# A change to a kernel

A Trainium2 kernel in raw Bass. Each change is traced through the code before it is run; then its result is given, and at the end why.

## The inputs

From the reference program:

~~~python
kernel_name = 'mk_prb_d1_jaxref_r8_c0c512'
~~~

The reference program's inputs, by name, type and shape:

~~~text
L0_attn_hidden_states: float32 [2, 512, 512]
L0_attn_qkv_w: float32 [12288, 512]
L0_attn_out_w: float32 [512, 4096]
L0_attn_gate_w: float32 [4096, 512]
L0_attn_norm_w: float32 [4096]
L0_ffn_W_base: float32 [512, 512]
L0_ffn_b_base: float32 [512]
L0_ffn_W_router: float32 [8, 512]
L0_ffn_A: float32 [8, 16, 512]
L0_ffn_B: float32 [8, 512, 16]
~~~

## The kernel

This version passes the check below. Parts that the changes do not touch are left out, as marked.

~~~python
from contextlib import ExitStack
import concourse.bass as bass
from concourse import mybir
F32 = mybir.dt.float32
F32R = mybir.dt.float32r
ALU = mybir.AluOpType
ACT = mybir.ActivationFunctionType
AX = mybir.AxisListType
P = 128
BATCH, SEQ, HID = 2, 512, 512
HEADS, D = 32, 128
KC = HID // P
TB = SEQ // P
NTB = BATCH * TB
GH = 2
GROUPS = HEADS // GH
STEPS = GH * BATCH
EXPERTS, RANK, TOP_K = 8, 16, 2
ER = EXPERTS * RANK
LORA_SCALING = 32 / RANK
EPS = 1e-5
V_AT = (1, 1 + TB)
PROJ = 3 * STEPS + NTB
PROJ0 = (0, 3 + TB, 2 * (3 + TB), 2 * (3 + TB) + 3)
SPLIT = TB - 1
P_LEN = tuple(SEQ - P * j for j in range(TB))
P_AT = tuple(sum(P_LEN[:j]) for j in range(TB))
P_COLS = sum(P_LEN[:SPLIT])
ORDER = (3, 0, 1, 2)
FIRST_CHUNKS = 5
CONSTS = 5
RAW_SLOTS = 5
GROUP_CHUNKS = 10
SLOPES = tuple(2.0 ** (-8.0 / HEADS * (h + 1)) * (1.0 - 1 / (32 - 1 + 1e-5) + 1e-5) for h in range(HEADS))
def at_least(eng, sem, value):
    if isinstance(value, int) and value <= 0:
        return
    eng.wait_ge(sem, value)
def build(nc, x, w_chunks, norm_w, a_router, b_base, slopes, out):
# ... lines 40 to 42 left out
    with ctx:
        def sb(name, shape, dt=F32):
            return ctx.enter_context(nc.sbuf_tensor(name, shape, dt))
        def bank(name):
            return ctx.enter_context(nc.psum_tensor(name, [P, 512], F32))
        def sem(name):
            return ctx.enter_context(nc.semaphore(name))
        xhi = sb("xhi", [P, KC, BATCH * SEQ], F32R)
        xlo = sb("xlo", [P, KC, BATCH * SEQ], F32R)
        acc = sb("acc", [P, NTB, HID])
        decay = sb("decay", [P, HEADS, 2 * P])
        table = sb("table", [P, SEQ])
        raw = sb("raw", [P, RAW_SLOTS, 512])
# ... lines 56 to 61 left out
        qf = sb("qf", [P, SEQ])
        kf = sb("kf", [P, SEQ])
# ... lines 64 to 71 left out
        pf = sb("pf", [P, sum(P_LEN)])
        p_hi = sb("p_hi", [P, P_COLS], F32R)
        p_lo = sb("p_lo", [P, P_COLS], F32R)
        tanh_g = sb("tanh_g", [P, SEQ])
# ... lines 76 to 79 left out
        sum_sq = sb("sum_sq", [P, BATCH, SEQ])
        ident = sb("ident", [P, P])
        ones = sb("ones", [P, 1])
        slope = sb("slope", [P, HEADS])
        far = sb("far", [P, 2, HEADS])
        norm = sb("norm", [P, HEADS])
        half_norm = sb("half_norm", [P, HEADS])
# ... lines 87 to 89 left out
        rs = sb("rs", [P, 4, NTB])
        diff = square[:, 0:2 * P]
        free = decay[:, :, :].rearrange("p h n -> p (h n)")
        taken = [0]
        def take(*shape):
            n = 1
            for d in shape:
                n *= d
            part = free[:, taken[0]:taken[0] + n]
            taken[0] += n
            if len(shape) == 1:
                return part
            names = "abc"[:len(shape)]
            sizes = {k: d for k, d in zip(names, shape)}
            return part.rearrange(f"p ({' '.join(names)}) -> p {' '.join(names)}", **sizes)
        x_again = take(NTB, HID)
        ar = take(KC, ER + EXPERTS)
        base_b = take(HID)
        h_keep = take(NTB, ER)
        sm = [take(NTB, EXPERTS) for _ in range(8)]
        sm1 = [take(NTB) for _ in range(8)]
        xf = [qf, kf]
        hw_hi = g_hi[0:2]
        hw_lo = g_lo[0:2]
        proj = [bank(f"proj{i}") for i in range(2)]
        score = [bank(f"score{i}") for i in range(3)]
        att = bank("att")
        outp = [bank(f"outp{i}") for i in range(2)]
        S = {j: score[i % 3][:, 0:P_LEN[j]] for i, j in enumerate(ORDER)}
        ffn = [(proj + outp + [att])[t % 5] for t in range(NTB)]
        x_in = [sem(f"x_in{t}") for t in range(NTB)]
        slope_in = sem("slope_in")
        raw_in = [sem(f"raw_in{i}") for i in range(RAW_SLOTS)]
        norm_in = sem("norm_in")
        again_in = sem("again_in")
        consts = sem("consts")
        diff_made = sem("diff_made")
        decay_made = sem("decay_made")
        ln = sem("ln")
        pow_ready = sem("pow_ready")
        pow_done = sem("pow_done")
        xn_ready = sem("xn_ready")
        turned = sem("turned")
        xhi_done = sem("xhi_done")
        xlo_done = sem("xlo_done")
        acc_zero = sem("acc_zero")
        whi_done = sem("whi_done")
        wlo_done = sem("wlo_done")
        proj_ready = sem("proj_ready")
        proj_free = sem("proj_free")
# ... lines 140 to 142 left out
        klo_done = sem("klo_done")
        vhi_done = sem("vhi_done")
        vlo_done = sem("vlo_done")
        gate_done = sem("gate_done")
        table_done = sem("table_done")
        scores_ready = sem("scores_ready")
        masked = sem("masked")
        phi_done = sem("phi_done")
        plo_done = sem("plo_done")
        att_ready = sem("att_ready")
        gated_done = sem("gated_done")
# ... lines 154 to 158 left out
        acc_done = sem("acc_done")
        late_in = sem("late_in")
        xf_done = sem("xf_done")
        h_ready = sem("h_ready")
        h_read = sem("h_read")
# ... lines 164 to 175 left out
        def chunk(kind, i, c):
            hi, lo = {"qkg": (qkg_hi[i], qkg_lo[i]), "v": (wv_hi, wv_lo), "o": (wo_hi, wo_lo)}[kind]
            return hi[:, c, :], lo[:, c, :]
        def first_weights():
            return [chunk("qkg", 0, 0), chunk("v", 0, 0), chunk("v", 0, 1), chunk("qkg", 0, 1), chunk("qkg", 0, 2)]
        def weights():
            return [chunk("qkg", 1, 0), chunk("qkg", 1, 1), chunk("qkg", 1, 2), chunk("o", 0, 0), chunk("o", 0, 1),
                    chunk("qkg", 0, 0), chunk("v", 0, 0), chunk("qkg", 0, 1), chunk("qkg", 0, 2), chunk("v", 0, 1)]
        CHUNKS_OF_STEP = (2, 2, 3, 3)
        def slot_bank(s, k):
            return (PROJ0[s] + k) % 2
        block = ctx.enter_context(nc.Block())
        @block.sync
        def _(sp):
            def load(q, slot):
                sp.dma_start(raw[:, slot, :], w_chunks[bass.ds(q, 1)].rearrange("a p n -> (a p) n")).then_inc(raw_in[slot], 16)
            for t in range(NTB):
                sp.dma_start(acc[:, t, :], x_tok[:, t, :]).then_inc(x_in[t], 16)
                if t == TB - 1:
                    load(0, 0)
            for q in range(1, FIRST_CHUNKS):
                load(q, q)
            with sp.Fori(0, GROUPS) as g:
                for c in range(GROUP_CHUNKS):
                    sp.wait_ge(wlo_done, GROUP_CHUNKS * g + c + 1)
                    load(GROUP_CHUNKS * g + FIRST_CHUNKS + c, c % RAW_SLOTS)
            sp.wait_ge(table_done, 3 * HEADS)
            sp.dma_start(ar, a_router).then_inc(late_in, 16)
            sp.dma_start(base_b, b_base.rearrange("(a h) -> a h", a=1).to_broadcast([P, HID])).then_inc(again_in, 16)
            sp.dma_start(x_again, x_tok).then_inc(again_in, 16)
            for t in range(NTB):
                sp.wait_ge(result_done, t + 1)
                sp.dma_start(out_tok[:, t, :], acc[:, t, :]).then_inc(stored, 16)
            sp.wait_ge(stored, 16 * NTB)
        @block.gpsimd
        def _(pool):
            pool.iota(tanh_g[:, 0:2 * P].bitcast(mybir.dt.int32), pattern=[[-1, 2 * P]], base=0,
                      channel_multiplier=1).then_inc(diff_made, 1)
            pool.wait_ge(diff_made, 1)
            pool.tensor_copy(diff, tanh_g[:, 0:2 * P].bitcast(mybir.dt.int32)).then_inc(diff_made, 1)
            pool.wait_ge(diff_made, 2)
            pool.affine_select(out=diff, in_=diff, compare_op=ALU.is_ge, fill=-1e6, base=0,
                               pattern=[[1, 2 * P]], channel_multiplier=-1).then_inc(diff_made, 1)
            pool.memset(ident[:], 0.0).then_inc(consts, 1)
            pool.wait_ge(consts, 1)
            pool.affine_select(out=ident[:], in_=ident[:], compare_op=ALU.not_equal, fill=1.0, base=0,
                               pattern=[[-1, P]], channel_multiplier=1).then_inc(consts, 1)
            pool.memset(minus_half[:], -0.5).then_inc(consts, 1)
            pool.memset(ones[:], 1.0).then_inc(consts, 1)
            pool.memset(sum_sq[:], 0.0).then_inc(consts, 1)
            def power(n, cols):
                pool.wait_ge(consts, 3)
                pool.wait_ge(pow_ready, n)
                pool.tensor_tensor(rs[:, 1, cols], rs[:, 0, cols], minus_half[:, cols], ALU.pow).then_inc(pow_done, 1)
            def split_lo(hi, lo, n, slot):
                pool.wait_ge(whi_done, n + 1)
                pool.tensor_tensor(lo, raw[:, slot, :], hi.bitcast(F32), ALU.subtract).then_inc(wlo_done, 1)
            for n, (hi, lo) in enumerate(first_weights()):
                if n < BATCH:
                    power(n + 1, slice(n * TB, (n + 1) * TB))
                pool.wait_ge(raw_in[n], 16)
                pool.tensor_copy(hi, raw[:, n, :]).then_inc(whi_done, 1)
                split_lo(hi, lo, n, n)
            pool.wait_ge(turned, NTB)
            pool.memset(acc[:], 0.0).then_inc(acc_zero, 1)
            def add_square(n, b):
                pool.wait_ge(square_done, n + 1)
                at_least(pool, summed, n)
                pool.tensor_tensor(sum_sq[:, b, :], sum_sq[:, b, :], square[:], ALU.add).then_inc(summed, 1)
            pool.wait_ge(consts, CONSTS)
            def group(g, first=False):
                chunks = weights()
                c = 0
                for s in range(STEPS):
                    n = STEPS * g + s
                    for i in range(CHUNKS_OF_STEP[s]):
                        if i == 1 and not (first and s == 0):
                            add_square(n - 1, (s - 1) % 2)
                        hi, lo = chunks[c]
                        split_lo(hi, lo, GROUP_CHUNKS * g + FIRST_CHUNKS + c, c % RAW_SLOTS)
                        c += 1
            group(0, first=True)
            with pool.Fori(1, GROUPS) as g:
                group(g)
            add_square(STEPS * GROUPS - 1, 1)
            pool.wait_ge(again_in, 32)
            for t in range(NTB):
                pool.tensor_tensor(x_again[:, t, :], x_again[:, t, :], base_b[:], ALU.add).then_inc(xb_done, 1)
            power(3, slice(0, NTB))
        @block.scalar
        def _(act):
            act.dma_start(slope[:], slopes.rearrange("(a h) -> a h", a=1).to_broadcast([P, HEADS])).then_inc(slope_in, 16)
            act.dma_start(norm[:], norm_w).then_inc(norm_in, 16)
            act.wait_ge(slope_in, 16)
            act.wait_ge(diff_made, 3)
            for i in range(2):
                act.activation(far[:, i, :], slope[:], ACT.Exp, scale=-float(P * (i + 1))).then_inc(decay_made, 1)
            def decays(heads):
                for h in heads:
                    act.activation(decay[:, h, :], diff, ACT.Exp, scale=SLOPES[h]).then_inc(decay_made, 1)
            def transposed_hi(b):
                for t in range(b * TB, (b + 1) * TB):
                    act.wait_ge(turned, t + 1)
                    act.activation(xhi[:, :, t * P:(t + 1) * P], score[t % 2][:, :].rearrange("p (c n) -> p c n", c=KC),
                                   ACT.Copy).then_inc(xhi_done, 1)
            decays(range(20))
            transposed_hi(0)
            decays(range(20, HEADS))
            transposed_hi(1)
            def split_hi(hi, slot):
                act.activation(hi, raw[:, slot, :], ACT.Copy).then_inc(whi_done, 1)
            act.preload_act_table_set("silu_and_others")
            def group(g, first=False):
                chunks = weights()
                c = 0
                for s in range(STEPS):
                    n = STEPS * g + s
                    h, b = s // 2, s % 2
                    slot = PROJ * g + PROJ0[s]
                    last = not (first and s == 0)
                    def weight():
                        nonlocal c
                        act.wait_ge(raw_in[c % RAW_SLOTS], 16 * (2 * g + 2 + c // RAW_SLOTS))
                        if c == 0:
                            at_least(act, proj_ready, PROJ * g)
                            if first:
                                act.wait_ge(wlo_done, FIRST_CHUNKS)
                        if c == 3:
                            at_least(act, out_ready, NTB * g)
                        if c == 5:
                            act.wait_ge(proj_ready, PROJ * g + PROJ0[2])
                        split_hi(chunks[c][0], c % RAW_SLOTS)
                        c += 1
# ... lines 309 to 326 left out
                    if s < BATCH:
                        at_least(act, att_ready, STEPS * g - 1 + s)
                        for t in range(TB + 1):
                            if t < TB:
# ... lines 331 to 333 left out
                                act.activation(vf[t][:] if t < SPLIT else v_last[s][:],
                                               proj[slot_bank(s, 1 + t)][:, 0:GH * D], ACT.Silu).then_inc(proj_free, 1)
                            if 1 <= t <= SPLIT:
                                act.wait_ge(proj_free, slot + 1 + t)
                                act.activation(v_hi[s][:, t - 1, :], vf[t - 1][:], ACT.Copy).then_inc(vhi_done, 1)
                    k_slot = 1 + (TB if s < BATCH else 0)
                    act.wait_ge(proj_ready, slot + k_slot + 1)
                    act.activation(kf[:], proj[slot_bank(s, k_slot)][:, :], ACT.Silu).then_inc(proj_free, 1)
                    if CHUNKS_OF_STEP[s] == 3:
                        weight()
                    act.wait_ge(proj_free, slot + k_slot + 1)
                    act.activation(k_hi[:], kf[:, 0:SPLIT * P], ACT.Copy).then_inc(khi_done, 1)
                    act.wait_ge(proj_ready, slot + k_slot + 2)
                    at_least(act, gated_done, n)
                    act.activation(tanh_g[:], proj[slot_bank(s, k_slot + 1)][:, :], ACT.Tanh,
                                   scale=0.5).then_inc(proj_free, 1)
                    for j in range(SPLIT):
                        act.wait_ge(masked, TB * n + ORDER.index(j) + 1)
                        cols = slice(P_AT[j], P_AT[j] + P_LEN[j])
                        act.activation(p_hi[:, cols], pf[:, cols], ACT.Copy).then_inc(phi_done, 1)
            group(0, first=True)
            with act.Fori(1, GROUPS) as g:
                group(g)
            N = STEPS * GROUPS
            act.wait_ge(att_ready, N)
            act.wait_ge(summed, N - 1)
            act.activation(square[:], att[:, :], ACT.Square).then_inc(square_done, 1)
            act.wait_ge(gated_done, N)
            act.activation(g_hi[STEPS - 1][:], gated[:], ACT.Copy).then_inc(ghi_done, 1)
            act.wait_ge(route, 2)
            act.activation(sm[2], sm[1], ACT.Exp).then_inc(route_act, 1)
            for t in range(2):
                act.wait_ge(hw_turned, t + 1)
                act.activation(hw_hi[t][:], score[t][:, :], ACT.Copy).then_inc(hwhi_done, 1)
        @block.vector
        def _(dve):
            done = [0]
            def link(ins):
                done[0] += 1
                ins.then_inc(ln, 1)
                dve.wait_ge(ln, done[0])
            def refine(k, cols):
                v, y, a, b = (rs[:, i, cols] for i in range(4))
                dve.wait_ge(pow_done, k)
                link(dve.tensor_tensor(a, y, y, ALU.mult))
                link(dve.tensor_tensor(b, a, v, ALU.mult))
                link(dve.tensor_scalar(a, b, -0.5, 1.5, ALU.mult, ALU.add))
                link(dve.tensor_tensor(y, y, a, ALU.mult))
            def statistics(b):
                for t in range(b * TB, (b + 1) * TB):
                    dve.wait_ge(x_in[t], 16)
                    dve.bn_stats(stats[:, t, :], acc[:, t, :]).then_inc(ln, 1)
                done[0] += TB
                dve.wait_ge(ln, done[0])
                for t in range(b * TB, (b + 1) * TB):
                    dve.bn_aggr(mean_var[:, t, :], stats[:, t, :]).then_inc(ln, 1)
                done[0] += TB
                dve.wait_ge(ln, done[0])
                cols = slice(b * TB, (b + 1) * TB)
                dve.tensor_scalar(rs[:, 0, cols], mean_var[:, cols, 1], EPS, None, ALU.add).then_inc(pow_ready, 1)
            def normalise(b):
                dve.wait_ge(pow_ready, b + 1)
                refine(b + 1, slice(b * TB, (b + 1) * TB))
                for t in range(b * TB, (b + 1) * TB):
                    dve.tensor_scalar(acc[:, t, :], acc[:, t, :], mean_var[:, t, 0:1], rs[:, 1, t:t + 1],
                                      ALU.subtract, ALU.mult).then_inc(xn_ready, 1)
            def transposed_lo(b):
                for t in range(b * TB, (b + 1) * TB):
                    dve.wait_ge(xhi_done, t + 1)
                    dve.tensor_tensor(xlo[:, :, t * P:(t + 1) * P],
                                      score[t % 2][:, :].rearrange("p (c n) -> p c n", c=KC),
                                      xhi[:, :, t * P:(t + 1) * P].bitcast(F32), ALU.subtract).then_inc(xlo_done, 1)
            statistics(0)
            normalise(0)
            transposed_lo(0)
            statistics(1)
            normalise(1)
            transposed_lo(1)
            dve.wait_ge(decay_made, HEADS + 2)
            dve.wait_ge(norm_in, 16)
            link(dve.tensor_scalar(half_norm[:], norm[:], 0.5, None, ALU.mult))
            def finish_att(g, s):
                n = STEPS * g + s
                dve.wait_ge(square_done, n + 1)
                dve.wait_ge(gate_done, n + 1)
                at_least(dve, glo_done, n)
                dve.tensor_tensor(gated[:], att[:, :], tanh_g[:], ALU.mult).then_inc(gated_done, 1)
            def gated_lo(g, s):
                n = STEPS * g + s
                dve.wait_ge(ghi_done, n + 1)
                dve.tensor_tensor(g_lo[s][:], gated[:], g_hi[s][:].bitcast(F32), ALU.subtract).then_inc(glo_done, 1)
            def add_out(o, b):
                for t in range(TB):
                    dve.wait_ge(out_ready, o + t + 1)
                    dve.tensor_tensor(acc[:, b * TB + t, :], acc[:, b * TB + t, :], outp[t % 2][:, :],
                                      ALU.add).then_inc(acc_done, 1)
            def group(g, first=False):
                for s in range(STEPS):
                    n = STEPS * g + s
                    h, b = s // 2, s % 2
                    if b == 0:
                        head = GH * g + h
                        at_least(dve, masked, TB * n)
                        dve.tensor_copy(table[:, 0:2 * P], decay[:, bass.ds(head, 1), :].rearrange("p a n -> p (a n)")).then_inc(table_done, 1)
                        for i in range(2):
                            dve.tensor_scalar(table[:, (2 + i) * P:(3 + i) * P],
                                              decay[:, bass.ds(head, 1), P:2 * P].rearrange("p a n -> p (a n)"),
                                              far[:, i, bass.ds(head, 1)], None, ALU.mult).then_inc(table_done, 1)
                    dve.wait_ge(qhi_done, n + 1)
                    dve.tensor_tensor(q_lo[:], qf[:], q_hi[:].bitcast(F32), ALU.subtract).then_inc(qlo_done, 1)
                    if not (first and s == 0):
                        gp, sp_ = (g, s - 1) if s else (g - 1, STEPS - 1)
                        finish_att(gp, sp_)
                        gated_lo(gp, sp_)
                    if s < BATCH:
                        for t in range(SPLIT):
                            dve.wait_ge(vhi_done, SPLIT * (BATCH * g + s) + t + 1)
                            dve.tensor_tensor(v_lo[s][:, t, :], vf[t][:], v_hi[s][:, t, :].bitcast(F32),
                                              ALU.subtract).then_inc(vlo_done, 1)
                    dve.wait_ge(khi_done, n + 1)
                    dve.tensor_tensor(k_lo[:], kf[:, 0:SPLIT * P], k_hi[:].bitcast(F32), ALU.subtract).then_inc(klo_done, 1)
                    if first and s == 3:
                        dve.wait_ge(acc_zero, 1)
                    if s == 3:
                        add_out(NTB * g, 0)
                    if s == 0 and not first:
                        add_out(NTB * g - TB, 1)
                    if b == 0:
                        dve.wait_ge(table_done, 3 * (GH * g + h) + 3)
                    for i, j in enumerate(ORDER):
                        dve.wait_ge(scores_ready, TB * n + i + 1)
                        at_least(dve, plo_done, SPLIT * n)
                        dve.tensor_tensor(pf[:, P_AT[j]:P_AT[j] + P_LEN[j]], S[j], table[:, 0:P_LEN[j]],
                                          ALU.mult).then_inc(masked, 1)
                    dve.wait_ge(proj_free, PROJ * g + PROJ0[s] + 3 + (TB if s < BATCH else 0))
                    dve.tensor_scalar(tanh_g[:], tanh_g[:], 1.0, half_norm[:, bass.ds(GH * g + h, 1)],
                                      ALU.add, ALU.mult).then_inc(gate_done, 1)
                    for j in range(SPLIT):
                        dve.wait_ge(phi_done, SPLIT * n + j + 1)
                        cols = slice(P_AT[j], P_AT[j] + P_LEN[j])
                        dve.tensor_tensor(p_lo[:, cols], pf[:, cols], p_hi[:, cols].bitcast(F32),
                                          ALU.subtract).then_inc(plo_done, 1)
            group(0, first=True)
            with dve.Fori(1, GROUPS) as g:
                group(g)
            def make_xf(t):
                if t >= 2:
                    dve.wait_ge(h_ready, t - 1)
                dve.tensor_tensor(xf[t % 2][:, :].rearrange("p (c n) -> p c n", c=KC),
                                  xhi[:, :, t * P:(t + 1) * P].bitcast(F32),
                                  xlo[:, :, t * P:(t + 1) * P].bitcast(F32), ALU.add).then_inc(xf_done, 1)
            def read_h(t):
                dve.wait_ge(h_ready, t + 1)
                dve.tensor_copy(h_keep[:, t, :], proj[t % 2][:, 0:ER]).then_inc(h_read, 1)
                dve.tensor_copy(sm[0][:, t, :], proj[t % 2][:, ER:ER + EXPERTS]).then_inc(h_read, 1)
            make_xf(0)
            make_xf(1)
            for t in range(NTB):
                read_h(t)
                if t + 2 < NTB:
                    make_xf(t + 2)
            dve.wait_ge(h_read, 2 * NTB)
            def experts(a):
                return a.unsqueeze(2).to_broadcast([P, NTB, EXPERTS])
            link(dve.tensor_reduce(sm1[0], sm[0], AX.X, ALU.max))
            dve.tensor_tensor(sm[1], sm[0], experts(sm1[0]), ALU.subtract).then_inc(route, 2)
            finish_att(GROUPS - 1, STEPS - 1)
            gated_lo(GROUPS - 1, STEPS - 1)
# ... lines 502 to 505 left out
            for e in range(EXPERTS):
                dve.memset(sm[4][:, :, e:e + 1], float(EXPERTS - e)).then_inc(ln, 1)
            done[0] += EXPERTS
            dve.wait_ge(ln, done[0])
            for k in range(TOP_K):
                left = 3 if k == 0 else 5
                link(dve.tensor_reduce(sm1[3 + k], sm[left], AX.X, ALU.max))
                link(dve.tensor_tensor(sm[6], sm[left], experts(sm1[3 + k]), ALU.is_equal))
                link(dve.tensor_tensor(sm[6], sm[6], sm[4], ALU.mult))
                link(dve.tensor_reduce(sm1[5], sm[6], AX.X, ALU.max))
                link(dve.tensor_tensor(sm[6], sm[4], experts(sm1[5]), ALU.is_equal))
                if k == 0:
                    link(dve.scalar_tensor_tensor(out=sm[5], in0=sm[6], scalar=-4.0,
                                                  in1=sm[3], op0=ALU.mult, op1=ALU.add))
                    link(dve.tensor_copy(sm[7], sm[6]))
                else:
                    link(dve.tensor_tensor(sm[7], sm[7], sm[6], ALU.add))
            link(dve.tensor_tensor(sm1[5], sm1[3], sm1[4], ALU.add))
            link(dve.reciprocal(sm1[6], sm1[5]))
            link(dve.scalar_tensor_tensor(out=sm[6], in0=sm[3], scalar=LORA_SCALING,
                                          in1=sm[7], op0=ALU.mult, op1=ALU.mult))
            link(dve.tensor_tensor(sm[5], sm[6], experts(sm1[6]), ALU.mult))
            for t in range(NTB):
                hv = h_keep[:, t, :].rearrange("p (e r) -> p e r", e=EXPERTS)
                dve.tensor_tensor(hv, hv, sm[5][:, t, :].unsqueeze(2).to_broadcast([P, EXPERTS, RANK]),
                                  ALU.mult).then_inc(hw_done, 1)
            add_out(NTB * GROUPS - TB, 1)
            for t in range(2):
                dve.wait_ge(hwhi_done, t + 1)
                dve.tensor_tensor(hw_lo[t][:], score[t][:, :], hw_hi[t][:].bitcast(F32), ALU.subtract).then_inc(hwlo_done, 1)
            dve.wait_ge(rms_ready, 1)
            dve.tensor_scalar(rs[:, 0, :], score[2][:, 0:NTB], 1.0 / (HEADS * D), EPS, ALU.mult, ALU.add).then_inc(pow_ready, 1)
            dve.wait_ge(pow_ready, 3)
            refine(3, slice(0, NTB))
            dve.wait_ge(acc_done, NTB * GROUPS)
            for t in range(NTB):
                dve.wait_ge(xb_done, t + 1)
                dve.scalar_tensor_tensor(out=acc[:, t, :], in0=acc[:, t, :], scalar=rs[:, 1, t:t + 1],
                                         in1=x_again[:, t, :], op0=ALU.mult, op1=ALU.add).then_inc(part_done, 1)
            for t in range(NTB):
                dve.wait_ge(part_done, t + 1)
                dve.wait_ge(ffn_ready, t + 1)
                dve.tensor_tensor(acc[:, t, :], ffn[t][:, :], acc[:, t, :], ALU.add).then_inc(result_done, 1)
        @block.tensor
        def _(pe):
            def three(out_, a_hi, a_lo, b_hi, b_lo, start, stop):
                pe.matmul(out_, a_hi, b_hi, start=start, stop=False)
                pe.matmul(out_, a_hi, b_lo, start=False, stop=False)
                return pe.matmul(out_, a_lo, b_hi, start=False, stop=stop)
            def transposes(b):
                for t in range(b * TB, (b + 1) * TB):
                    pe.wait_ge(xn_ready, t + 1)
                    at_least(pe, xlo_done, t - 1)
                    for c in range(KC):
                        mm = pe.transpose(score[t % 2][:, c * P:(c + 1) * P], acc[:, t, c * P:(c + 1) * P], ident[:])
                    mm.then_inc(turned, 1)
            def project(g, s, h, c, k):
                b = s % 2
                slot = PROJ * g + PROJ0[s] + k
                at_least(pe, proj_free, slot - 1)
                for kc in range(KC):
                    w = slice(kc * P, (kc + 1) * P)
                    x_ = slice(b * SEQ, (b + 1) * SEQ)
                    mm = three(proj[slot_bank(s, k)][:, :], qkg_hi[h][:, c, w], qkg_lo[h][:, c, w],
                               xhi[:, kc, x_], xlo[:, kc, x_], kc == 0, kc == KC - 1)
                mm.then_inc(proj_ready, 1)
            def project_v(g, s):
                for t in range(TB):
                    slot = PROJ * g + PROJ0[s] + 1 + t
                    at_least(pe, proj_free, slot - 1)
                    tok = slice((s * TB + t) * P, (s * TB + t + 1) * P)
                    for kc in range(KC):
                        w = slice((kc % 2) * 256, (kc % 2) * 256 + 256)
                        mm = three(proj[slot_bank(s, 1 + t)][:, 0:GH * D], xhi[:, kc, tok], xlo[:, kc, tok],
                                   wv_hi[:, kc // 2, w], wv_lo[:, kc // 2, w], kc == 0, kc == KC - 1)
                    mm.then_inc(proj_ready, 1)
            def attend(g, s):
                n = STEPS * g + s
                h, b = s // 2, s % 2
                pe.wait_ge(plo_done, SPLIT * (n + 1))
                if h == 0:
                    pe.wait_ge(vlo_done, SPLIT * (BATCH * g + b + 1))
                at_least(pe, gated_done, n)
                e = slice(h * D, (h + 1) * D)
                for j in range(SPLIT):
                    cols = slice(P_AT[j], P_AT[j] + P_LEN[j])
                    three(att[:, j * P:SEQ], v_hi[b][:, j, e], v_lo[b][:, j, e], p_hi[:, cols], p_lo[:, cols],
                          j == 0, False)
                pe.matmul(att[:, SPLIT * P:SEQ], v_last[b][:, e], pf[:, P_AT[SPLIT]:P_AT[SPLIT] + P],
                          start=False, stop=True).then_inc(att_ready, 1)
            def output(o, b, g, last_step):
                pe.wait_ge(glo_done, STEPS * g + last_step + 1)
                pe.wait_ge(wlo_done, GROUP_CHUNKS * g + FIRST_CHUNKS + 5)
                for t in range(TB):
                    at_least(pe, acc_done, o + t - 1)
                    for h in range(GH):
                        s = h * BATCH + b
                        tok = slice(t * P, (t + 1) * P)
                        mm = three(outp[t % 2][:, :], g_hi[s][:, tok], g_lo[s][:, tok], wo_hi[:, h, :], wo_lo[:, h, :],
                                   h == 0, h == GH - 1)
                    mm.then_inc(out_ready, 1)
            def scores(g, s):
                n = STEPS * g + s
                pe.wait_ge(klo_done, n + 1)
                for i, j in enumerate(ORDER):
                    key = slice(j * P, (j + 1) * P)
                    if i == 3:
                        pe.wait_ge(masked, TB * n + 1)
                    if j == SPLIT:
                        mm = pe.matmul(S[j], kf[:, key], qf[:, key], start=True, stop=True)
                    else:
                        mm = three(S[j], k_hi[:, key], k_lo[:, key], q_hi[:, j * P:SEQ], q_lo[:, j * P:SEQ], True, True)
                    mm.then_inc(scores_ready, 1)
            def group(g, first=False):
                for s in range(STEPS):
                    h = s // 2
                    if s == 0:
                        pe.wait_ge(wlo_done, GROUP_CHUNKS * g + 1)
                    if s == 2:
                        pe.wait_ge(wlo_done, GROUP_CHUNKS * g + FIRST_CHUNKS + 3)
                    project(g, s, h, 0, 0)
                    if s:
                        attend(g, s - 1)
                    elif not first:
                        attend(g - 1, STEPS - 1)
                    else:
                        transposes(1)
                    k = 1
                    if s == 0:
                        pe.wait_ge(wlo_done, 3 if first else GROUP_CHUNKS * g + FIRST_CHUNKS)
                    if s < BATCH:
                        project_v(g, s)
                        k += TB
                    if first and s == 0:
                        pe.wait_ge(wlo_done, FIRST_CHUNKS)
                    if first and s == 1:
                        pe.wait_ge(xlo_done, NTB)
                    project(g, s, h, 1, k)
                    project(g, s, h, 2, k + 1)
                    if s == 0 and not first:
                        output(NTB * g - TB, 1, g - 1, 3)
                    if s == 3:
                        output(NTB * g, 0, g, 2)
                    scores(g, s)
            pe.wait_ge(consts, CONSTS)
            transposes(0)
            pe.wait_ge(xlo_done, TB)
            group(0, first=True)
            with pe.Fori(1, GROUPS) as g:
                group(g)
            pe.wait_ge(late_in, 16)
            pe.wait_ge(proj_free, PROJ * GROUPS)
            for t in range(NTB):
                pe.wait_ge(xf_done, t + 1)
                if t >= 2:
                    pe.wait_ge(h_read, 2 * (t - 1))
                for kc in range(KC):
                    mm = pe.matmul(proj[t % 2][:, 0:ER + EXPERTS], xf[t % 2][:, kc * P:(kc + 1) * P], ar[:, kc, :],
                                   start=kc == 0, stop=kc == KC - 1)
                mm.then_inc(h_ready, 1)
            attend(GROUPS - 1, STEPS - 1)
            pe.wait_ge(wlo_done, GROUP_CHUNKS * GROUPS + FIRST_CHUNKS)
            pe.wait_ge(h_read, 2 * NTB)
            def base(t):
                tok = slice(t * P, (t + 1) * P)
                for kc in range(KC):
                    w_hi, w_lo = (qkg_hi[0][:, kc, :], qkg_lo[0][:, kc, :]) if kc < 3 else (wv_hi[:, 0, :], wv_lo[:, 0, :])
                    three(ffn[t][:, :], xhi[:, kc, tok], xlo[:, kc, tok], w_hi, w_lo, kc == 0, False)
            def expert(t):
                tok = slice((t % TB) * P, (t % TB + 1) * P)
                mm = three(ffn[t][:, :], hw_hi[t // TB][:, tok], hw_lo[t // TB][:, tok], wv_hi[:, 1, :],
                           wv_lo[:, 1, :], False, True)
                mm.then_inc(ffn_ready, 1)
            base(0)
            base(1)
            output(NTB * GROUPS - TB, 1, GROUPS - 1, 3)
            pe.wait_ge(summed, STEPS * GROUPS)
            for t in range(NTB):
                mm = pe.matmul(score[2][:, t:t + 1], sum_sq[:, t // TB, (t % TB) * P:(t % TB + 1) * P], ones[:],
                               start=True, stop=True)
            mm.then_inc(rms_ready, 1)
            for t in range(NTB):
                pe.wait_ge(hw_done, t + 1)
                mm = pe.transpose(score[t // TB][:, (t % TB) * P:(t % TB + 1) * P], h_keep[:, t, :], ident[:])
                if t % TB == TB - 1:
                    mm.then_inc(hw_turned, 1)
            pe.wait_ge(gated_done, STEPS * GROUPS)
            pe.wait_ge(acc_done, NTB * GROUPS)
            for t in range(2, 5):
                base(t)
            for t in range(NTB):
                pe.wait_ge(hwlo_done, t // TB + 1)
                if t >= 5:
                    pe.wait_ge(result_done, t - 4)
                    base(t)
                expert(t)
def kernel(L0_attn_hidden_states, L0_attn_qkv_w, L0_attn_out_w, L0_attn_gate_w, L0_attn_norm_w,
# ... lines 703 to 707 left out
    def rows(w):
        return np.asarray(w).T.reshape(KC, P, -1).transpose(1, 0, 2)
# ... lines 710 to 714 left out
    base = rows(L0_ffn_W_base)
# ... lines 716 to 732 left out
    args = [nc.dram_tensor(n, a.shape, mb.dt.from_np(a.dtype), kind="ExternalInput").ap() for n, a in arrays.items()]
    args.append(nc.dram_tensor("out", (BATCH, SEQ, HID), F32, kind="ExternalOutput").ap())
# ... lines 735 to 738 left out
~~~

## The check

Each version is built for the chip and then run in the instruction-level simulator with its race detector on. The run must end, and the outputs must be finite and agree with the reference within bounds. A version can fail by a data race, a semaphore race, a deadlock, NaN or inf, wrong values, a read of memory that it has not written, or a refusal by the build. The simulator fills memory that was never written with NaN and refuses most reads of bytes that still belong to an earlier tile.

## Change 1, to the kernel above

~~~diff
--- before.py
+++ after.py
@@ -108,7 +108,7 @@
         h_keep = take(NTB, ER)
         sm = [take(NTB, EXPERTS) for _ in range(8)]
         sm1 = [take(NTB) for _ in range(8)]
-        xf = [qf, kf]
+        xf = [qf, kf, pf[:, 0:HID], pf[:, HID:2 * HID]]
         hw_hi = g_hi[0:2]
         hw_lo = g_lo[0:2]
         proj = [bank(f"proj{i}") for i in range(2)]
@@ -116,7 +116,8 @@
         att = bank("att")
         outp = [bank(f"outp{i}") for i in range(2)]
         S = {j: score[i % 3][:, 0:P_LEN[j]] for i, j in enumerate(ORDER)}
-        ffn = [(proj + outp + [att])[t % 5] for t in range(NTB)]
+        turn = [score[0], score[1], att, outp[0]]
+        ffn = [proj[0], proj[1], score[2], outp[0], outp[1], proj[0], proj[1], score[2]]
         x_in = [sem(f"x_in{t}") for t in range(NTB)]
         slope_in = sem("slope_in")
         raw_in = [sem(f"raw_in{i}") for i in range(RAW_SLOTS)]
@@ -209,11 +210,9 @@
             sp.wait_ge(stored, 16 * NTB)
         @block.gpsimd
         def _(pool):
-            pool.iota(tanh_g[:, 0:2 * P].bitcast(mybir.dt.int32), pattern=[[-1, 2 * P]], base=0,
-                      channel_multiplier=1).then_inc(diff_made, 1)
+            pool.iota(diff, pattern=[[-1, 2 * P]], base=0, channel_multiplier=1,
+                      allow_small_or_imprecise_dtypes=True).then_inc(diff_made, 1)
             pool.wait_ge(diff_made, 1)
-            pool.tensor_copy(diff, tanh_g[:, 0:2 * P].bitcast(mybir.dt.int32)).then_inc(diff_made, 1)
-            pool.wait_ge(diff_made, 2)
             pool.affine_select(out=diff, in_=diff, compare_op=ALU.is_ge, fill=-1e6, base=0,
                                pattern=[[1, 2 * P]], channel_multiplier=-1).then_inc(diff_made, 1)
             pool.memset(ident[:], 0.0).then_inc(consts, 1)
@@ -230,12 +229,14 @@
             def split_lo(hi, lo, n, slot):
                 pool.wait_ge(whi_done, n + 1)
                 pool.tensor_tensor(lo, raw[:, slot, :], hi.bitcast(F32), ALU.subtract).then_inc(wlo_done, 1)
-            for n, (hi, lo) in enumerate(first_weights()):
-                if n < BATCH:
-                    power(n + 1, slice(n * TB, (n + 1) * TB))
-                pool.wait_ge(raw_in[n], 16)
-                pool.tensor_copy(hi, raw[:, n, :]).then_inc(whi_done, 1)
+            first = first_weights()
+            power(1, slice(0, TB))
+            pool.wait_ge(raw_in[0], 16)
+            pool.tensor_copy(first[0][0], raw[:, 0, :]).then_inc(whi_done, 1)
+            for n, (hi, lo) in enumerate(first):
                 split_lo(hi, lo, n, n)
+                if n == 2:
+                    power(2, slice(TB, NTB))
             pool.wait_ge(turned, NTB)
             pool.memset(acc[:], 0.0).then_inc(acc_zero, 1)
             def add_square(n, b):
@@ -266,24 +267,29 @@
         def _(act):
             act.dma_start(slope[:], slopes.rearrange("(a h) -> a h", a=1).to_broadcast([P, HEADS])).then_inc(slope_in, 16)
             act.dma_start(norm[:], norm_w).then_inc(norm_in, 16)
-            act.wait_ge(slope_in, 16)
-            act.wait_ge(diff_made, 3)
-            for i in range(2):
-                act.activation(far[:, i, :], slope[:], ACT.Exp, scale=-float(P * (i + 1))).then_inc(decay_made, 1)
+            act.preload_act_table_set("exp_and_others")
+            act.wait_ge(diff_made, 2)
             def decays(heads):
                 for h in heads:
                     act.activation(decay[:, h, :], diff, ACT.Exp, scale=SLOPES[h]).then_inc(decay_made, 1)
             def transposed_hi(b):
                 for t in range(b * TB, (b + 1) * TB):
                     act.wait_ge(turned, t + 1)
-                    act.activation(xhi[:, :, t * P:(t + 1) * P], score[t % 2][:, :].rearrange("p (c n) -> p c n", c=KC),
+                    act.activation(xhi[:, :, t * P:(t + 1) * P], turn[t % 4][:, :].rearrange("p (c n) -> p c n", c=KC),
                                    ACT.Copy).then_inc(xhi_done, 1)
-            decays(range(20))
-            transposed_hi(0)
-            decays(range(20, HEADS))
-            transposed_hi(1)
             def split_hi(hi, slot):
                 act.activation(hi, raw[:, slot, :], ACT.Copy).then_inc(whi_done, 1)
+            decays(range(26))
+            transposed_hi(0)
+            act.wait_ge(whi_done, 1)
+            for n in range(1, FIRST_CHUNKS):
+                act.wait_ge(raw_in[n], 16)
+                split_hi(first_weights()[n][0], n)
+                if n == 2:
+                    decays(range(26, HEADS))
+                    act.wait_ge(slope_in, 16)
+                    for i in range(2):
+                        act.activation(far[:, i, :], slope[:], ACT.Exp, scale=-float(P * (i + 1))).then_inc(decay_made, 1)
             act.preload_act_table_set("silu_and_others")
             def group(g, first=False):
                 chunks = weights()
@@ -343,6 +349,8 @@
                         weight()
                     act.wait_ge(proj_free, slot + k_slot + 1)
                     act.activation(k_hi[:], kf[:, 0:SPLIT * P], ACT.Copy).then_inc(khi_done, 1)
+                    if first and s == 0:
+                        transposed_hi(1)
                     act.wait_ge(proj_ready, slot + k_slot + 2)
                     at_least(act, gated_done, n)
                     act.activation(tanh_g[:], proj[slot_bank(s, k_slot + 1)][:, :], ACT.Tanh,
@@ -401,14 +409,13 @@
                 for t in range(b * TB, (b + 1) * TB):
                     dve.wait_ge(xhi_done, t + 1)
                     dve.tensor_tensor(xlo[:, :, t * P:(t + 1) * P],
-                                      score[t % 2][:, :].rearrange("p (c n) -> p c n", c=KC),
+                                      turn[t % 4][:, :].rearrange("p (c n) -> p c n", c=KC),
                                       xhi[:, :, t * P:(t + 1) * P].bitcast(F32), ALU.subtract).then_inc(xlo_done, 1)
             statistics(0)
             normalise(0)
             transposed_lo(0)
             statistics(1)
             normalise(1)
-            transposed_lo(1)
             dve.wait_ge(decay_made, HEADS + 2)
             dve.wait_ge(norm_in, 16)
             link(dve.tensor_scalar(half_norm[:], norm[:], 0.5, None, ALU.mult))
@@ -452,6 +459,8 @@
                                               ALU.subtract).then_inc(vlo_done, 1)
                     dve.wait_ge(khi_done, n + 1)
                     dve.tensor_tensor(k_lo[:], kf[:, 0:SPLIT * P], k_hi[:].bitcast(F32), ALU.subtract).then_inc(klo_done, 1)
+                    if first and s == 0:
+                        transposed_lo(1)
                     if first and s == 3:
                         dve.wait_ge(acc_zero, 1)
                     if s == 3:
@@ -465,33 +474,33 @@
                         at_least(dve, plo_done, SPLIT * n)
                         dve.tensor_tensor(pf[:, P_AT[j]:P_AT[j] + P_LEN[j]], S[j], table[:, 0:P_LEN[j]],
                                           ALU.mult).then_inc(masked, 1)
-                    dve.wait_ge(proj_free, PROJ * g + PROJ0[s] + 3 + (TB if s < BATCH else 0))
-                    dve.tensor_scalar(tanh_g[:], tanh_g[:], 1.0, half_norm[:, bass.ds(GH * g + h, 1)],
-                                      ALU.add, ALU.mult).then_inc(gate_done, 1)
                     for j in range(SPLIT):
                         dve.wait_ge(phi_done, SPLIT * n + j + 1)
                         cols = slice(P_AT[j], P_AT[j] + P_LEN[j])
                         dve.tensor_tensor(p_lo[:, cols], pf[:, cols], p_hi[:, cols].bitcast(F32),
                                           ALU.subtract).then_inc(plo_done, 1)
+                    dve.wait_ge(proj_free, PROJ * g + PROJ0[s] + 3 + (TB if s < BATCH else 0))
+                    dve.tensor_scalar(tanh_g[:], tanh_g[:], 1.0, half_norm[:, bass.ds(GH * g + h, 1)],
+                                      ALU.add, ALU.mult).then_inc(gate_done, 1)
             group(0, first=True)
             with dve.Fori(1, GROUPS) as g:
                 group(g)
             def make_xf(t):
-                if t >= 2:
-                    dve.wait_ge(h_ready, t - 1)
-                dve.tensor_tensor(xf[t % 2][:, :].rearrange("p (c n) -> p c n", c=KC),
+                if t >= 4:
+                    dve.wait_ge(h_ready, t - 3)
+                dve.tensor_tensor(xf[t % 4][:, :].rearrange("p (c n) -> p c n", c=KC),
                                   xhi[:, :, t * P:(t + 1) * P].bitcast(F32),
                                   xlo[:, :, t * P:(t + 1) * P].bitcast(F32), ALU.add).then_inc(xf_done, 1)
             def read_h(t):
                 dve.wait_ge(h_ready, t + 1)
-                dve.tensor_copy(h_keep[:, t, :], proj[t % 2][:, 0:ER]).then_inc(h_read, 1)
-                dve.tensor_copy(sm[0][:, t, :], proj[t % 2][:, ER:ER + EXPERTS]).then_inc(h_read, 1)
-            make_xf(0)
-            make_xf(1)
+                dve.tensor_copy(h_keep[:, t, :], score[t % 2][:, 0:ER]).then_inc(h_read, 1)
+                dve.tensor_copy(sm[0][:, t, :], score[t % 2][:, ER:ER + EXPERTS]).then_inc(h_read, 1)
+            for t in range(3):
+                make_xf(t)
             for t in range(NTB):
                 read_h(t)
-                if t + 2 < NTB:
-                    make_xf(t + 2)
+                if t + 3 < NTB:
+                    make_xf(t + 3)
             dve.wait_ge(h_read, 2 * NTB)
             def experts(a):
                 return a.unsqueeze(2).to_broadcast([P, NTB, EXPERTS])
@@ -515,6 +524,7 @@
                 link(dve.tensor_reduce(sm1[5], sm[6], AX.X, ALU.max))
                 link(dve.tensor_tensor(sm[6], sm[4], experts(sm1[5]), ALU.is_equal))
                 if k == 0:
+                    add_out(NTB * GROUPS - TB, 1)
                     link(dve.scalar_tensor_tensor(out=sm[5], in0=sm[6], scalar=-4.0,
                                                   in1=sm[3], op0=ALU.mult, op1=ALU.add))
                     link(dve.tensor_copy(sm[7], sm[6]))
@@ -529,12 +539,11 @@
                 hv = h_keep[:, t, :].rearrange("p (e r) -> p e r", e=EXPERTS)
                 dve.tensor_tensor(hv, hv, sm[5][:, t, :].unsqueeze(2).to_broadcast([P, EXPERTS, RANK]),
                                   ALU.mult).then_inc(hw_done, 1)
-            add_out(NTB * GROUPS - TB, 1)
             for t in range(2):
                 dve.wait_ge(hwhi_done, t + 1)
                 dve.tensor_tensor(hw_lo[t][:], score[t][:, :], hw_hi[t][:].bitcast(F32), ALU.subtract).then_inc(hwlo_done, 1)
             dve.wait_ge(rms_ready, 1)
-            dve.tensor_scalar(rs[:, 0, :], score[2][:, 0:NTB], 1.0 / (HEADS * D), EPS, ALU.mult, ALU.add).then_inc(pow_ready, 1)
+            dve.tensor_scalar(rs[:, 0, :], att[:, 0:NTB], 1.0 / (HEADS * D), EPS, ALU.mult, ALU.add).then_inc(pow_ready, 1)
             dve.wait_ge(pow_ready, 3)
             refine(3, slice(0, NTB))
             dve.wait_ge(acc_done, NTB * GROUPS)
@@ -555,9 +564,9 @@
             def transposes(b):
                 for t in range(b * TB, (b + 1) * TB):
                     pe.wait_ge(xn_ready, t + 1)
-                    at_least(pe, xlo_done, t - 1)
+                    at_least(pe, xlo_done, t - 3)
                     for c in range(KC):
-                        mm = pe.transpose(score[t % 2][:, c * P:(c + 1) * P], acc[:, t, c * P:(c + 1) * P], ident[:])
+                        mm = pe.transpose(turn[t % 4][:, c * P:(c + 1) * P], acc[:, t, c * P:(c + 1) * P], ident[:])
                     mm.then_inc(turned, 1)
             def project(g, s, h, c, k):
                 b = s % 2
@@ -583,8 +592,6 @@
                 n = STEPS * g + s
                 h, b = s // 2, s % 2
                 pe.wait_ge(plo_done, SPLIT * (n + 1))
-                if h == 0:
-                    pe.wait_ge(vlo_done, SPLIT * (BATCH * g + b + 1))
                 at_least(pe, gated_done, n)
                 e = slice(h * D, (h + 1) * D)
                 for j in range(SPLIT):
@@ -623,13 +630,13 @@
                         pe.wait_ge(wlo_done, GROUP_CHUNKS * g + 1)
                     if s == 2:
                         pe.wait_ge(wlo_done, GROUP_CHUNKS * g + FIRST_CHUNKS + 3)
+                    if first and s == 1:
+                        pe.wait_ge(xlo_done, NTB)
                     project(g, s, h, 0, 0)
                     if s:
                         attend(g, s - 1)
                     elif not first:
                         attend(g - 1, STEPS - 1)
-                    else:
-                        transposes(1)
                     k = 1
                     if s == 0:
                         pe.wait_ge(wlo_done, 3 if first else GROUP_CHUNKS * g + FIRST_CHUNKS)
@@ -638,9 +645,9 @@
                         k += TB
                     if first and s == 0:
                         pe.wait_ge(wlo_done, FIRST_CHUNKS)
-                    if first and s == 1:
-                        pe.wait_ge(xlo_done, NTB)
                     project(g, s, h, 1, k)
+                    if first and s == 0:
+                        transposes(1)
                     project(g, s, h, 2, k + 1)
                     if s == 0 and not first:
                         output(NTB * g - TB, 1, g - 1, 3)
@@ -653,19 +660,6 @@
             group(0, first=True)
             with pe.Fori(1, GROUPS) as g:
                 group(g)
-            pe.wait_ge(late_in, 16)
-            pe.wait_ge(proj_free, PROJ * GROUPS)
-            for t in range(NTB):
-                pe.wait_ge(xf_done, t + 1)
-                if t >= 2:
-                    pe.wait_ge(h_read, 2 * (t - 1))
-                for kc in range(KC):
-                    mm = pe.matmul(proj[t % 2][:, 0:ER + EXPERTS], xf[t % 2][:, kc * P:(kc + 1) * P], ar[:, kc, :],
-                                   start=kc == 0, stop=kc == KC - 1)
-                mm.then_inc(h_ready, 1)
-            attend(GROUPS - 1, STEPS - 1)
-            pe.wait_ge(wlo_done, GROUP_CHUNKS * GROUPS + FIRST_CHUNKS)
-            pe.wait_ge(h_read, 2 * NTB)
             def base(t):
                 tok = slice(t * P, (t + 1) * P)
                 for kc in range(KC):
@@ -676,23 +670,36 @@
                 mm = three(ffn[t][:, :], hw_hi[t // TB][:, tok], hw_lo[t // TB][:, tok], wv_hi[:, 1, :],
                            wv_lo[:, 1, :], False, True)
                 mm.then_inc(ffn_ready, 1)
+            pe.wait_ge(wlo_done, GROUP_CHUNKS * GROUPS + FIRST_CHUNKS)
+            pe.wait_ge(proj_free, PROJ * GROUPS)
             base(0)
             base(1)
+            pe.wait_ge(late_in, 16)
+            for t in range(NTB):
+                pe.wait_ge(xf_done, t + 1)
+                if t >= 2:
+                    pe.wait_ge(h_read, 2 * (t - 1))
+                for kc in range(KC):
+                    mm = pe.matmul(score[t % 2][:, 0:ER + EXPERTS], xf[t % 4][:, kc * P:(kc + 1) * P], ar[:, kc, :],
+                                   start=kc == 0, stop=kc == KC - 1)
+                mm.then_inc(h_ready, 1)
+            attend(GROUPS - 1, STEPS - 1)
+            base(2)
             output(NTB * GROUPS - TB, 1, GROUPS - 1, 3)
+            pe.wait_ge(gated_done, STEPS * GROUPS)
             pe.wait_ge(summed, STEPS * GROUPS)
             for t in range(NTB):
-                mm = pe.matmul(score[2][:, t:t + 1], sum_sq[:, t // TB, (t % TB) * P:(t % TB + 1) * P], ones[:],
+                mm = pe.matmul(att[:, t:t + 1], sum_sq[:, t // TB, (t % TB) * P:(t % TB + 1) * P], ones[:],
                                start=True, stop=True)
             mm.then_inc(rms_ready, 1)
+            pe.wait_ge(acc_done, NTB * GROUPS)
+            base(3)
             for t in range(NTB):
                 pe.wait_ge(hw_done, t + 1)
                 mm = pe.transpose(score[t // TB][:, (t % TB) * P:(t % TB + 1) * P], h_keep[:, t, :], ident[:])
                 if t % TB == TB - 1:
                     mm.then_inc(hw_turned, 1)
-            pe.wait_ge(gated_done, STEPS * GROUPS)
-            pe.wait_ge(acc_done, NTB * GROUPS)
-            for t in range(2, 5):
-                base(t)
+            base(4)
             for t in range(NTB):
                 pe.wait_ge(hwlo_done, t // TB + 1)
                 if t >= 5:
~~~

### Trace

1. Hunks in order.
- `xf` grows to four buffers, adding `pf[:, 0:HID]` and `pf[:, HID:2 * HID]`.
- New `turn` list (score[0], score[1], att, outp[0]); `ffn` banks remapped.
- Pool: iota goes straight into `diff`, so `diff_made` totals 2.
- Pool: hi of chunk 0 only; `power(2)` comes after the third split.
- Act: `far` moves later, chunks 1 to 4 are split on Act, and `transposed_hi(1)` moves into step 0 after `k_hi`.
- DVE: `transposed_lo` reads `turn`; the second half moves after `k_lo` in step 0.
- DVE: the gate op goes after the p_lo loop.
- DVE tail: xf depth 4, routing read from score, `add_out` earlier, rms read from att.
- PE: `transposes` use `turn` with `xlo_done` t - 3; `vlo_done` wait removed from attend.
- PE: `transposes(1)` sits between projections 1 and 2 of step 0; the `xlo_done` wait for step 1 comes earlier.
- PE tail reordered over the new banks.

2. Iota and diff. The iota writes 256 fp32 values into `diff` with increment 1, Pool waits 1, and the affine_select makes it 2. Act waits `diff_made, 2` before the decays. Values lie within ±255, exact in fp32. `tanh_g` is no longer scratch. This closes on `act.wait_ge(diff_made, 2)`.

3. Can `whi_done` be met by the wrong increment? Pool makes value 1; Act executes `act.wait_ge(whi_done, 1)` and then makes 2 to 5. Pool's `split_lo` waits n + 1 = 1..5 in turn. One producer at a time, ordered. Group chunks start with `act.wait_ge(wlo_done, FIRST_CHUNKS)`. Closed.

4. Does the startup deadlock? Pool `power(2)` needs `pow_ready` 2, from DVE `statistics(1)` after `transposed_lo(0)`. That needs `xhi_done` 1..4 from Act, which needs only `turned` 1..4. PE `transposes(0)` needs `xn_ready` 1..4, after `power(1)`. Pool's splits 0..2 need Act's chunks 1 and 2, which follow `transposed_hi(0)`. Act's `far` and last decays need only DMA and diff; `decay_made` totals 26 + 6 + 2 = 34, which matches `HEADS + 2`. PE needs `wlo_done` 5 before projection 1, and Pool reaches it after `power(2)`. No cycle.

5. PE step 0 of the first group, with real numbers. Slots: q = 0, v = 1..4, k = 5, gate = 6. The order is q, v, k, `transposes(1)`, gate, `scores(0, 0)`. In `transposes(1)`, t = 4, 5, 6, 7 write turn[0..3] = score[0], score[1], att, outp[0], with `at_least(pe, xlo_done, t - 3)` asking 1, 2, 3, 4. These were all met by batch 0, so the earlier contents are read. The write side closes.

6. What reads those four banks afterwards? Act `transposed_hi(1)` waits `turned` 5..8 and reads turn[0..3]. DVE `transposed_lo(1)` waits `xhi_done` 5..8 and reads the same banks. Question: does the next writer of score[0] wait for these readers?

7. The next writer is `scores(0, 0)`. With ORDER = (3, 0, 1, 2), i = 0 writes `S[3]` = score[0], columns 0..127, by `pe.matmul(S[j], kf[:, key], qf[:, key], start=True, stop=True)`. Then i = 1 writes `S[0]` = score[1], 512 columns. PE waits between `transposes(1)` and this write:
- gate projection, slot 6: `at_least(pe, proj_free, slot - 1)` = 5, the Silu of the last v slot;
- `pe.wait_ge(klo_done, n + 1)` = 1.
The wait `masked, TB * n + 1` stands only before i = 3.

8. Does `klo_done` 1 imply the reads? DVE issues `k_lo` with `klo_done` and only then `transposed_lo(1)`. `k_lo` waits `khi_done` 1, and Act issues `k_hi` before `transposed_hi(1)`. So `klo_done` can be 1 while Act has yet to read score[0] and DVE has read none of it. Before the change `transposed_lo(1)` preceded the whole DVE group, so `klo_done` came behind it on the same FIFO queue, and the order was covered. The move puts the signal ahead of the reads.

9. Could an unseen wait close it? Act lines 309 to 326 (in `group`) are left out, but the missing wait belongs on PE, whose stream is printed in full. The `proj_free` count of 5 is the v Silu for slot 4, issued before the k Silu and `k_hi`. The only `xlo_done, NTB` wait is at `first and s == 1`, after `scores(0, 0)`. The gate projection's matmuls give time but no semaphore order. The Trainium skill's PSUM page asks that a bank shared by two engines be guarded by semaphores per bank and quadrant, and says the hardware does not arbitrate. So score[0] and score[1] have a PE write unordered with an Act read and a DVE read. Finding: a race.

10. att and outp[0]: the next att writer is `attend(0, 0)` in step 1, after `xlo_done, NTB`; outp[0] is later still. These two banks close.

11. The removed `vlo_done` wait: `attend` waits `plo_done` SPLIT * (n + 1), and DVE issues `v_lo` of that step before `p_lo` on its FIFO queue. Closed. The gate op reads `tanh_g` after `proj_free` slot 7 in step 0, and Act rewrites it only after `gated_done`. Closed.

12. Tail aliases. `pf[:, 0:1024]` becomes xf[2..3], while the last attend reads columns 1152..1279; `p_lo` and `p_hi` reads of the lower columns precede through `phi_done` and DVE order. Closed.

13. Tail banks. base(0) and base(1) follow `proj_free, PROJ * GROUPS`. Routing matmuls write score[0..1] after `xf_done`, which is behind all masked reads on DVE. base(2) in score[2] is behind them as well. The att rms writes wait `gated_done` 64, which is behind the Square via `square_done`. base(3) and base(4) in outp wait `acc_done`. For t = 5, 6, 7 the waits on `result_done` 1, 2, 3 free proj[0], proj[1], score[2]. DVE's early `add_out` needs only `output`, which follows gated_lo, so no cycle appears.

14. Weighing: everything else closes. The score[0]/score[1] reuse in the first step is met on every schedule as a missing order, even where the gate matmuls make an actual overlap unlikely in time. A detector that goes by ordering should report it before any value can matter. The forecast is a data race on PSUM in step 0.

Verdict before the run: it fails with a data race (chance of passing: 10 in 100).

### Result

The version failed with a data race.

~~~text
PsumBankConflict: PSUM bank conflict (core 0): PE WRITE(score0) and the earlier Activation READ(score0) both use PSUM bank 2, partitions 0-31, and nothing orders them: the earlier instruction is Activation instruction #58 and engine PE is only synchronized with Activation instructions through #57.
Prior Instruction I-420 : ACT Activation wait:S[turned]>=5 out=[dt.float32r@xhi_set+512:[[4096, 128], [1024, 4], [1, 128]]] in=[dt.float32@score0_set:[[512, 128], [1, 512]], 0, 1, 0] func=ActivationFunctionType.Copy  update:S[xhi_done]++1
Current Instruction I-1702 :  PE Matmult wait:S[klo_done]>=1 out=[dt.float32@score0_set:[[512, 128], [1, 128]]] in=[dt.float32@qf_set+384:[[512, 128], [1, 128]], dt.float32@kf_set+384:[[512, 128], [1, 128]]] start_tensor_calc=True stop_tensor_calc=True tile_size=(128, 128) tile_position=(0, 0)  update:S[scores_ready]++1
~~~

## Trying a fix

Steps 7 to 9 found this fault. The matmult with `klo_done` 1 writes `score[0]`, while Activation #58, waiting `turned` 5, reads it, and PE is ordered only through #57. The first `scores` needs `xlo_done` 8, which covers the Act and DVE reads of both banks.

~~~diff
--- before.py
+++ after.py
@@ -654,4 +654,6 @@
                     if s == 3:
                         output(NTB * g, 0, g, 2)
+                    if first and s == 0:
+                        pe.wait_ge(xlo_done, NTB)
                     scores(g, s)
             pe.wait_ge(consts, CONSTS)
~~~

Each DVE subtraction waits for its Act copy, so `xlo_done` 8 puts all eight readers before `S[3]` and `S[0]` are written. The wait stands after `transposes(1)` and the gate projection, and DVE needs no score to reach `transposed_lo(1)`, so no cycle forms. No count or space changes. The step 1 wait becomes redundant but harmless. The remaining risk is a second fault in the reordered tail, where the printed waits appear to cover each bank. Chance of passing: 87 in 100.

The patched version failed with a data race.

~~~text
RaceCondition: Single-core race (core 0)
WRITE(pf) without proper synchronization with prior op READ(pf) which is DVE instruction #1122, but this WRITE is only synchronized with DVE instructions through #1121.
Prior Instruction I-1377 : DVE TensorTensor wait:S[phi_done]>=R[DVE_tmp_1374] out=[dt.float32r@p_lo_set:[[1152, 128], [1, 512]]] in=[dt.float32@pf_set:[[1280, 128], [1, 512]], dt.float32@p_hi_set:[[1152, 128], [1, 512]]] op=AluOpType.subtract  update:S[plo_done]++1
Current Instruction I-1394 : DVE TensorTensor out=[dt.float32@pf_set:[[1280, 128], [1, 512]]] in=[dt.float32@xhi_set+256:[[4096, 128], [1024, 4], [1, 128]], dt.float32@xlo_set+256:[[4096, 128], [1024, 4], [1, 128]]] op=AluOpType.add  update:S[xf_done]++1
~~~

### A second try, on top of the first

The `score[0]` fault is gone; a second one that it hid now shows. DVE #1122, the last step's `p_lo` subtraction for j = 0, reads `pf` columns 0 to 511. `make_xf(2)` then writes those columns as `xf[2]`. DVE is synchronized with itself only through #1121, the last masked multiply, which the `phi_done` wait covers through Act. Change 1 put `xf[2]` and `xf[3]` in `pf` and made `make_xf(2)` run before any `h_ready` wait; step 12 took queue order as enough. `xf[3]`, columns 512 to 1023, meets the j = 1 and j = 2 reads in the same way. Each step adds SPLIT = 3 to `plo_done`, so 64 steps give 192. DVE has to wait for that total before writing either alias. One wait ahead of the `make_xf` loop serves both, as in-loop masked writes already wait for `plo_done`.

~~~diff
--- before.py
+++ after.py
@@ -496,4 +496,5 @@
                 dve.tensor_copy(h_keep[:, t, :], score[t % 2][:, 0:ER]).then_inc(h_read, 1)
                 dve.tensor_copy(sm[0][:, t, :], score[t % 2][:, ER:ER + EXPERTS]).then_inc(h_read, 1)
+            dve.wait_ge(plo_done, SPLIT * STEPS * GROUPS)
             for t in range(3):
                 make_xf(t)
~~~

The wait counts exactly the 3 * 4 * 16 = 192 increments that DVE has already issued, so it must end and orders every `p_lo` read before `xf[2]` and `xf[3]` are written. PE's last attend reads only columns 1152 to 1279 of `pf`, outside both aliases. Later buffers are reused behind `h_ready`. The tail's bank moves have not been shown clean by the runs, so another hidden race there is the main risk. Chance of passing: 86 in 100.

The patched version passed the check.

The runs confirm both faults and that the two waits clear them in the check; the patched version was not run on a chip. The patch cures both and keeps the rest of change 1. It asks slightly more order than needed: `xlo_done` 6 would cover `score[0]` and `score[1]`, and the second wait could stand just before `make_xf(2)` with a count of 190, since only the last step's j = 0 subtraction reads the columns of `xf[2]`. The second try is wrong that `xf[3]` meets its reads in the same way: `make_xf(3)` follows `read_h(0)`, whose wait for `h_ready` 1 stands behind PE's wait for `xf_done` 1, and DVE signals that from `make_xf(0)`, after all `p_lo` subtractions. The first wait gives up overlap of the first `scores` with the last two subtractions.

## Why change 1 failed

The first fault is decided by the rule on the PSUM skill page: two engines on one bank and quadrant must be ordered. Before the change the batch 1 subtractions stood ahead of DVE's whole group, so `klo_done` came after them.

A chip could be harmed too, since the page says an overlap raises `PSUM_COLLISION` and spoils the read. Whether the accesses would overlap in time was not run.

The second fault rests on the check's rule for one engine: a later write to bytes that an earlier compute instruction of the same engine reads needs a wait or an explicit drain that covers that read; queue order alone does not satisfy it. No run shows that a chip would be harmed by this second fault: both instructions stand in DVE's one in-order queue, and the read comes first. Before the change `xf` held only `qf` and `kf`, so no tail write went to `pf`.

The trace in hindsight. The forecast was right. Step 8 decided it: `klo_done` can be 1 while Act "has yet to read score[0]". Step 9 rules out the other PE waits correctly.

Step 4 is false where it says "Act's `far` and last decays need only DMA and diff". They also stand behind `act.wait_ge(whi_done, 1)`, which Pool supplies after `power(1)`. There is still no cycle. The same step says `xhi_done` "needs only `turned` 1..4", but on Act's queue `transposed_hi(0)` also follows `act.wait_ge(diff_made, 2)`.

Steps 7 and 9 count `proj_free` 5 as the last v Silu, which rests partly on left-out Act lines. The patched version keeps the removed `vlo_done` wait out, which supports step 11 in the simulator. Step 11's "slot 7" should read count 7: by step 5's numbering the gate is slot 6.

Step 12 closes the `p_lo` reads of `pf` against `make_xf` by `phi_done` and "DVE order", and step 14 says "everything else closes". Under the check both are false: the run of the first try reported that pair, and the patched version, with a wait on `plo_done`, passed.

To carry over. When a reader of a PSUM bank is moved behind an instruction whose semaphore the bank's next writer waits on, check whether that semaphore still implies that the read has finished, for every engine that reads the bank. When a buffer is given a second use, look for a wait that covers its earlier reads, those of the writing engine included.
